# A change to a kernel

A Trainium2 kernel in raw Bass. Each change is traced through the code before it is run; then its result is given, and at the end why.

## The inputs

The reference program's inputs, by name, type and shape:

~~~text
x: float32 [2, 1024, 256]
ctx_1024: float32 [2, 77, 256]
L0_attn_g1: float32 [256]
L0_attn_Wq: float32 [1024, 256]
L0_attn_Wkv: float32 [128, 256]
L0_attn_Wout: float32 [256, 1024]
L0_attn_g2: float32 [256]
L0_xattn_W_q: float32 [256, 256]
L0_xattn_b_q: float32 [256]
L0_xattn_W_k: float32 [256, 256]
L0_xattn_b_k: float32 [256]
L0_xattn_W_v: float32 [256, 256]
L0_xattn_b_v: float32 [256]
L0_xattn_W_out: float32 [256, 256]
L0_xattn_b_out: float32 [256]
L0_ffn_w_router: float32 [256, 4]
L0_ffn_w_v: float32 [4, 256, 2048]
L0_ffn_w_proj: float32 [4, 1024, 256]
~~~

## The kernel

This version passes the check below. Parts that the changes do not touch are left out, as marked.

~~~python
from contextlib import ExitStack
import concourse.bass as bass
from concourse import mybir
F32 = mybir.dt.float32
F32R = mybir.dt.float32r
I32 = mybir.dt.int32
ACT = mybir.ActivationFunctionType
ALU = mybir.AluOpType
AX = mybir.AxisListType
P = 128
BATCH, SEQ, DIM = 2, 1024, 256
TOKENS = BATCH * SEQ
TILES = TOKENS // P
TPB = SEQ // P
CH = DIM // P
HEADS, DH = 16, 64
GROUPS = 4
HPG = HEADS // GROUPS
QKV = HEADS * DH + 2 * DH
NQ = 3
QB = QKV // NQ
HPB = QB // DH
CTX, CPAD = 77, 80
XH, XD = 16, 16
HK = XH * CPAD
HKC = HK // P
SB = 4 * CPAD
EXP, HID = 4, 1024
SORTED = TOKENS // P + EXP - 1
ROW = DIM + 1
EPS = 1e-5
SIM_SCALE = 16.0
NEG = -1e30
RING = 4
KV = TPB + 2
XS = 4
WB = 3
STAGES = [
    ("xattn_out", 0, -3, 0.00), ("heads_out", 3, -1, 0.02), ("z2_turn", 0, -2, 0.04),
    ("q_turn", 0, 1, 0.06), ("q_turn", 1, 1, 0.09), ("out_turn", 0, -1, 0.12), ("out_turn", 1, -1, 0.14),
    ("x2_logits", 0, -3, 0.15), ("q_turn", 2, 1, 0.17), ("norm_x", 0, 2, 0.19),
    ("q_turn", 3, 1, 0.21), ("q_turn", 4, 1, 0.23),
    ("heads_out", 0, 0, 0.26), ("out_proj", 0, -1, 0.27), ("z_turn", 0, 2, 0.30),
    ("scores", 0, -2, 0.33), ("scores", 1, -2, 0.37), ("xa_norm", 0, -1, 0.39),
    ("scores", 2, -2, 0.41), ("scores", 3, -2, 0.45),
    ("qkv", 0, 2, 0.48), ("x1_stats", 0, -1, 0.50), ("heads_out", 1, 0, 0.51), ("qkv", 1, 2, 0.53),
    ("probs_exp", 0, -2, 0.55), ("qkv", 2, 2, 0.57), ("z2_norm", 0, -1, 0.59), ("qkv_squares", 0, 2, 0.61),
    ("probs_sum", 0, -2, 0.63), ("qkv_sums", 0, 2, 0.66), ("probs_norm", 0, -2, 0.69),
    ("heads_out", 2, 0, 0.76), ("q_norm", 0, 2, 0.80), ("probs_turn", 0, -2, 0.83),
    ("q_high", 0, 2, 0.86), ("probs_turn", 1, -2, 0.88), ("q_low", 0, 2, 0.92), ("probs_turn", 2, -2, 0.94),
]
READER = {
    "z_turn": ["act"], "qkv": ["act"] * 3, "q_turn": ["act", "dve", "act", "dve", "act"],
    "heads_out": ["dve"] * 4, "out_turn": ["act"] * 2, "out_proj": ["dve"], "z2_turn": ["act"],
    "scores": ["dve"] * 4, "probs_turn": ["act", "dve", "act"], "xattn_out": ["dve"],
}
LN = 4
AHEAD = 3
LATER = {"pe": 0, "dve": 2, "act": 3, "pool": 3}
IDLE_POSITIONS = 8
FIRST_SLOT, LAST_SLOT = -2, TILES - 1 + 3
def plan_steps():
    steps, start = [], []
    for t in range(TILES):
        for g in range(GROUPS):
            start.append(len(steps))
            steps += [(t, g, j) for j in range(t % TPB + 1)]
    start.append(len(steps))
    return steps, start
def plan_side(start, freed):
    positions, side = [], []
    counts = {e: sum(1 for q, _ in freed if q == e) for e in ("act", "dve")}
    for slot in range(FIRST_SLOT, LAST_SLOT + 1):
        if 0 <= slot < TILES:
            ks = list(range(start[GROUPS * slot], start[GROUPS * (slot + 1)]))
        else:
            ks = [None] * IDLE_POSITIONS
        here = [[] for _ in ks]
        for name, part, shift, at in sorted(STAGES, key=lambda s: s[3]):
            t = slot + shift
            if not 0 <= t < TILES:
                continue
            job = None
            if name in READER:
                e = READER[name][part]
                counts[e] += 1
                job = len(freed)
                freed.append((e, counts[e]))
            here[int(at * len(ks))].append((name, part, t, job))
        positions += ks
        side += here
    return positions, side
def build(nc, x, wqkv_t, wout_t, g1, g2, ctx_t, xwq, xwk_t, xwv_t, xwout_t, biases, xbout,
          wr_t, w_v, w_proj, out):
    steps, group_start = plan_steps()
    N_STEPS = len(steps)
    setup = [("kv", m) for m in range(4)]
    for b in range(BATCH):
        setup += [("g", b, c, n) for c in range(CH) for n in range(4)]
        setup += [("bias", b, n) for n in range(4)]
        setup += [("v", b, n) for n in range(HKC)]
    freed = []
    for s in setup:
        e = "dve" if s[0] == "kv" else "act"
        freed.append((e, 1 + sum(1 for q, _ in freed if q == e)))
    positions, side = plan_side(group_start, freed)
    group_end = {group_start[n + 1] - 1: n for n in range(len(group_start) - 1)}
    job_of = {(name, part, t): job for here in side for name, part, t, job in here}
    N_SIDE = len(freed)
    x_rows = x.rearrange("(t p) d -> p t d", p=P)
    with ExitStack() as keep:
        def sem(name):
            return keep.enter_context(nc.semaphore(name))
        def sb(ctx, name, shape, dt=F32):
            return ctx.enter_context(nc.sbuf_tensor(name, shape, dt))
        under = ExitStack()
        fz = sb(under, "fz", [P, DIM])
        fzh = sb(under, "fzh", [P, CH, P], F32R)
        fzl = sb(under, "fzl", [P, CH, P], F32R)
        gate = sb(under, "gate", [P, 2, HID])
        hT = sb(under, "hT", [P, HID // P, P])
        under.close()
        xall = sb(keep, "xall", [P, TILES, ROW])
        ident = sb(keep, "ident", [P, P])
        half = sb(keep, "half", [P, HEADS + 2])
        logits = sb(keep, "logits", [P, TILES, EXP])
        pos_i = sb(keep, "pos_i", [P, TILES], I32)
        expert_i = sb(keep, "expert_i", [P, SORTED + 1], I32)
        tri = sb(keep, "tri", [P, P])
        ones = sb(keep, "ones", [P, P])
        pad_row = sb(keep, "pad_row", [P, ROW])
        idnum = sb(keep, "idnum", [P, TILES], I32)
        early = ExitStack()
        wqkv = sb(early, "wqkv", [P, CH, QKV])
        wout = sb(early, "wout", [P, HEADS * DH // P, DIM])
        g1c = sb(early, "g1c", [P, CH])
        g2b = sb(early, "g2b", [P, DIM])
        boutb = sb(early, "boutb", [P, DIM])
        wrb = sb(early, "wrb", [P, EXP, DIM])
        G = [sb(early, f"G{b}", [P, CH, HK]) for b in range(BATCH)]
        BI = [sb(early, f"BI{b}", [P, HK], F32R) for b in range(BATCH)]
        VP = [sb(early, f"VP{b}", [P, HKC, DIM]) for b in range(BATCH)]
        pick = sb(early, "pick", [P, P], F32R)
        stat = sb(early, "stat", [P, TILES, 6])
        mv = sb(early, "mv", [P, TILES, 2])
        rin = sb(early, "rin", [P, TILES])
        rstd = sb(early, "rstd", [P, TILES])
        floor = sb(early, "floor", [P, HEADS + 2])
        rn = sb(early, "rn", [P, HEADS + 2])
        temp = ExitStack()
# ... lines 151 to 157 left out
        kvT = sb(temp, "kvT", [P, 4, BATCH, CPAD])
        own = sb(temp, "own", [P, 8, CPAD])
        kbd = sb(temp, "kbd", [P, CH, 8, CPAD])
        vbd = sb(temp, "vbd", [P, CH, 8, CPAD])
# ... lines 162 to 230 left out
        S = [keep.enter_context(nc.psum_tensor(f"S{n}", [P, 512], F32)) for n in range(AHEAD)]
        O = [keep.enter_context(nc.psum_tensor(f"O{n}", [P, 512], F32)) for n in range(2)]
        W = [keep.enter_context(nc.psum_tensor(f"W{n}", [P, 512], F32)) for n in range(WB)]
        HT = [W[2], S[2]]
        sorted_rows = nc.dram_tensor("sorted_rows", [SORTED * P, ROW], F32, kind="Internal").ap()
# ... lines 236 to 320 left out
        def freed_wait(eng, job):
            if job >= WB:
                who, n = freed[job - WB]
                eng.wait_ge(act_freed if who == "act" else dve_freed, n)
        def store(pool, n):
            pool.wait_ge(res_ready, n + 1)
            pool.indirect_dma_start(out=out, out_offset=bass.IndirectOffsetOnAxis(
                ap=xs[:, n % XS, DIM:ROW].bitcast(I32), axis=0), in_=res[:, n % 2, :], in_offset=None,
                bounds_check=TOKENS - 1, oob_is_err=False).then_inc(stored[n % 2], 16)
        def program(engine):
            for n in range(len(positions) + LATER[engine]):
                k = positions[n] if n < len(positions) else None
                m = n - LATER[engine]
                yield k, side[m] if m >= 0 else []
        def freed_count(name, part, t):
            return freed[job_of[name, part, t]][1]
        def job_count(name, part, t):
            return job_of[name, part, t] + 1
        @block.sync
        def _(sp):
            for b in range(BATCH):
                sp.dma_start(xall[:, b * TPB:(b + 1) * TPB, 0:DIM], x_rows[:, b * TPB:(b + 1) * TPB, :])\
                    .then_inc(x_in[b], 16)
            sp.dma_start(wk[:], xwk_t.rearrange("(c p) n -> p c n", p=P)).then_inc(wk_in, 16)
            sp.dma_start(wv[:], xwv_t.rearrange("(c p) n -> p c n", p=P)).then_inc(wk_in, 16)
            sp.dma_start(ctxs[:], ctx_t.rearrange("(c p) n -> p c n", p=P)).then_inc(wk_in, 16)
            sp.dma_start(bcol[:], biases).then_inc(wk_in, 16)
            sp.dma_start(wq2[:], xwq.rearrange("(c p) n -> p c n", p=P)).then_inc(wk_in, 16)
            sp.dma_start(wo2[:], xwout_t.rearrange("(c p) n -> p c n", p=P)).then_inc(wk_in, 16)
            sp.dma_start(wout[:], wout_t.rearrange("(c p) n -> p c n", p=P)).then_inc(wo_in, 16)
            sp.wait_ge(consts, 14)
            for n in range(SORTED):
                sp.dma_start(sorted_rows[n * P:(n + 1) * P, :], pad_row[:]).then_inc(pad_out, 16)
            sp.wait_ge(logit_ready, TILES)
            sp.wait_ge(act_done, 1)
            sp.wait_ge(pe_done, 1)
            for n in range(EXP * CH):
                e, c = n // CH, n % CH
                if n >= 2:
                    sp.wait_ge(wlo_ready, n - 1)
                sp.dma_start(raw[:, n % 2, :], w_v[e, c * P:(c + 1) * P, :]).then_inc(raw_in[n % 2], 16)
                if c == 0:
                    sp.dma_start(wps[:, e], w_proj[e].rearrange("(c p) n -> p c n", p=P)).then_inc(ffn_w, 16)
            sp.wait_ge(scattered, 16 * TILES)
            for n in range(SORTED):
                if n >= XS:
                    sp.wait_ge(stored[(n - XS) % 2], 16 * ((n - XS) // 2 + 1))
                sp.dma_start(xs[:, n % XS, :], sorted_rows[n * P:(n + 1) * P, :]).then_inc(xs_in[n % XS], 16)
        @block.gpsimd
        def _(pool):
            nc.gpsimd.memset(ident[:], 0.0).then_inc(consts, 1)
            nc.gpsimd.memset(tri[:], 1.0).then_inc(consts, 1)
            nc.gpsimd.memset(own[:], 1.0).then_inc(consts, 1)
            nc.gpsimd.memset(rowm[:], 0.0).then_inc(consts, 1)
            nc.gpsimd.memset(half[:], -0.5).then_inc(consts, 1)
# ... lines 376 to 381 left out
            nc.gpsimd.affine_select(out=tri[:], in_=tri[:], compare_op=ALU.is_gt, fill=0.0, base=0,
                                    pattern=[[1, P]], channel_multiplier=-1).then_inc(consts, 1)
            nc.gpsimd.affine_select(out=own[:], in_=own[:], compare_op=ALU.is_ge, fill=0.0, base=0,
                                    pattern=[[-XD, 8], [0, CPAD]], channel_multiplier=1).then_inc(own_ok, 1)
            for n in range(2):
                nc.gpsimd.affine_select(out=rowm[:, n:n + 1], in_=rowm[:, n:n + 1], compare_op=ALU.not_equal,
                                        fill=1.0, base=-n, pattern=[[0, 1]], channel_multiplier=1).then_inc(consts, 1)
            pool.wait_ge(own_ok, 1)
            nc.gpsimd.affine_select(out=own[:], in_=own[:], compare_op=ALU.is_ge, fill=0.0, base=XD - 1,
                                    pattern=[[XD, 8], [0, CPAD]], channel_multiplier=-1).then_inc(own_ok, 1)
            nc.gpsimd.iota(xall[:, :, DIM:ROW].bitcast(I32), pattern=[[P, TILES], [0, 1]], base=0,
# ... lines 393 to 399 left out
            pool.wait_ge(rows_in, 48)
            nc.gpsimd.partition_broadcast(g2b[:], g2b[0:1, :]).then_inc(spread, 1)
            nc.gpsimd.partition_broadcast(boutb[:], boutb[0:1, :]).then_inc(spread, 1)
            nc.gpsimd.partition_broadcast(wrb[:].rearrange("p e n -> p (e n)"),
                                          wrb[0:1].rearrange("p e n -> p (e n)")).then_inc(spread, 1)
            pool.wait_ge(stats_in, 1)
            nc.gpsimd.tensor_tensor(rstd[:], rin[:], half[:, 0:TILES], ALU.pow).then_inc(rstd_ok, 1)
            n_root = 0
            def root():
                nonlocal n_root
                n_root += 1
                pool.wait_ge(ln_step, n_root)
                if n_root > LN:
                    pool.wait_ge(ln_step, n_root)
                nc.gpsimd.tensor_tensor(rs2[:, n_root % LN, :], ri2[:, n_root % LN, :], half[:, 0:1], ALU.pow).then_inc(ln_root, 1)
            for k, stages in program("pool"):
                if k is not None and steps[k][2] == steps[k][0] % TPB:
                    pool.wait_ge(p_ready, k + 1)
                    blk = pr[:, k % RING, :].rearrange("p (h q) -> p h q", h=HPG)
                    nc.gpsimd.affine_select(out=blk, in_=blk, compare_op=ALU.is_ge, fill=0.0, base=0,
                                            pattern=[[0, HPG], [1, P]], channel_multiplier=-1).then_inc(masked, 1)
                for name, part, t, job in stages:
                    if name == "qkv_sums":
                        pool.wait_ge(ssc_ready, t + 1)
                        if t >= 1:
                            pool.wait_ge(qn_ready, t)
                        nc.gpsimd.tensor_tensor(rn[:, 0:HEADS + 1], ssc[:, 0:HEADS + 1], half[:, 0:HEADS + 1],
                                                ALU.pow).then_inc(rn_ready, 1)
                    elif name == "q_low":
                        pool.wait_ge(qhi_ready, t + 1)
                        pool.wait_ge(qlo_ready, t + 1)
                        if t >= KV:
                            pool.wait_ge(pv_done, group_start[GROUPS * TPB * ((t - KV) // TPB + 1)])
                        vs = t % KV
                        nc.gpsimd.tensor_copy(vhi[:, vs, 0:DH], qhl[:, HEADS + 1, 0, :].bitcast(F32)).then_inc(v_ready, 1)
                        nc.gpsimd.tensor_copy(vlo[:, vs, 0:DH], qhl[:, HEADS + 1, 1, :].bitcast(F32)).then_inc(v_ready, 1)
                    elif name == "out_proj":
                        root()
                    elif name == "xa_norm":
                        pool.wait_ge(xa_ready, t + 1)
                        nc.gpsimd.tensor_tensor(xa[:], xa[:], g2b[:], ALU.mult).then_inc(xa_step, 1)
                        pool.wait_ge(xa_step, t + 1)
                        nc.gpsimd.tensor_tensor(xall[:, t, 0:DIM], xall[:, t, 0:DIM], xa[:], ALU.add)\
                            .then_inc(x1_ready, 1)
                    elif name == "x1_stats":
                        root()
                    elif name == "z2_norm":
                        pool.wait_ge(z2_ready, t + 1)
                        nc.gpsimd.tensor_tensor(xall[:, t, 0:DIM], xall[:, t, 0:DIM], boutb[:], ALU.add)\
                            .then_inc(x1b_ready, 1)
                    elif name == "probs_norm":
                        pool.wait_ge(rsm_ready, t + 1)
                        nc.gpsimd.tensor_tensor(sc[:], sc[:], rsm[:].unsqueeze(2).broadcast_to([P, XH, CPAD]),
                                                ALU.mult).then_inc(pn_ready, 1)
                    elif name == "xattn_out":
                        root()
            pool.wait_ge(pad_out, 16 * SORTED)
            pool.wait_ge(x2_ready, TILES)
            pool.wait_ge(logit_ready, TILES)
            nc.gpsimd.iota(tnum_i[:], pattern=[[1, SORTED + 1]], base=0, channel_multiplier=0).then_inc(tile_num, 1)
            pool.wait_ge(pos_ready, 1)
            for t in range(TILES):
                pool.indirect_dma_start(out=sorted_rows, out_offset=bass.IndirectOffsetOnAxis(ap=pos_i[:, t:t + 1], axis=0),
                                        in_=xall[:, t, :], in_offset=None).then_inc(scattered, 16)
            for n in range(SORTED):
                pool.wait_ge(f_step, n + 1)
                nc.gpsimd.tensor_tensor(frs[:], fri[:], half[:, 0:1], ALU.pow).then_inc(f_root, 1)
                if n >= 2:
                    store(pool, n - 2)
            store(pool, SORTED - 2)
            store(pool, SORTED - 1)
            for n in range(2):
                pool.wait_ge(stored[n], 16 * ((SORTED - n + 1) // 2))
        @block.scalar
        def _(act):
            carried = set()
            def carry_off(G_):
                if G_ in carried or (G_ == len(group_start) - 2 and False):
                    return
                carried.add(G_)
                act.wait_ge(pv_done, group_start[G_ + 1])
                if G_ >= 2:
                    act.wait_ge(rl_ready, G_ - 1)
                nc.scalar.copy(oT[0:DH + 1, G_ % 2, :], O[G_ % 2][0:DH + 1, :]).then_inc(ot_ready, 1)
            act.dma_start(wqkv[:], wqkv_t.rearrange("(c p) n -> p c n", p=P)).then_inc(w_in, 16)
            act.dma_start(g1c[:], g1).then_inc(w_in, 16)
            for job, s in enumerate(setup):
                if s[0] == "kv":
                    continue
                act.wait_ge(side_ready, job + 1)
                w = W[job % WB]
                if s[0] == "g":
                    _, b, c, n = s
                    nc.scalar.copy(G[b][:, c, n * SB:(n + 1) * SB], w[:, 0:SB]).then_inc(act_freed, 1)
                elif s[0] == "bias":
                    _, b, n = s
                    if b > 0 and n == 0:
                        act.wait_ge(bias_step, 5 * b)
                    nc.scalar.copy(braw[:, n * SB:(n + 1) * SB], w[:, 0:SB]).then_inc(act_freed, 1)
                else:
                    _, b, n = s
                    nc.scalar.copy(VP[b][:, n, :], w[:, 0:DIM]).then_inc(act_freed, 1)
            seen_last = False
            for k, stages in program("act"):
                seen_last = seen_last or k == N_STEPS - 1
                if k is not None:
                    act.wait_ge(s_ready, k + 1)
                    if k >= RING:
                        act.wait_ge(pl_ready, k - RING + 1)
                    nc.scalar.activation(pr[:, k % RING, :], S[k % AHEAD][:], ACT.Exp, scale=SIM_SCALE)\
                        .then_inc(p_ready, 1)
                    if k - AHEAD in group_end:
                        carry_off(group_end[k - AHEAD])
                for name, part, t, job in stages:
                    if name == "z_turn":
                        act.wait_ge(side_ready, job + 1)
                        if t >= 1:
                            act.wait_ge(side_ready, job_count("qkv", 2, t - 1))
                        nc.scalar.copy(zT[:].rearrange("p c n -> p (c n)"), W[job % WB][:, 0:DIM]).then_inc(act_freed, 1)
                    elif name == "qkv":
                        act.wait_ge(side_ready, job + 1)
                        if t >= 1 and part == 0:
                            act.wait_ge(qn_ready, t)
                            act.wait_ge(sq_ready, t)
                        nc.scalar.copy(qraw[:, part * QB:(part + 1) * QB], W[job % WB][:, 0:QB]).then_inc(act_freed, 1)
                    elif name == "qkv_squares":
                        act.wait_ge(act_freed, freed_count("qkv", 2, t))
                        if t >= 1:
                            act.wait_ge(ss_ready, t)
                        nc.scalar.activation(sq[:], qraw[:], ACT.Square).then_inc(sq_ready, 1)
                    elif name == "q_high":
                        act.wait_ge(qn_ready, t + 1)
                        if t >= 1:
                            act.wait_ge(side_ready, job_count("q_turn", 4, t - 1))
                            act.wait_ge(v_ready, 2 * t)
                            act.wait_ge(kdup_ready, 2 * t)
                        nc.scalar.copy(qhl[:, :, 0, :], qn[:]).then_inc(qhi_ready, 1)
                    elif name == "q_turn" and part in (0, 2):
                        act.wait_ge(side_ready, job + 1)
                        if t >= 2:
                            act.wait_ge(s_ready, group_start[GROUPS * (t - 1)])
                        nc.scalar.copy(qT[t % 2][:, 4 * part:4 * part + 4, :].rearrange("p h q -> p (h q)"),
                                       W[job % WB][:]).then_inc(act_freed, 1)
                    elif name == "q_turn" and part == 4:
                        act.wait_ge(side_ready, job + 1)
                        if t >= KV:
                            act.wait_ge(s_ready, group_start[GROUPS * TPB * ((t - KV) // TPB + 1)])
                        nc.scalar.copy(kT[:, t % KV].rearrange("p a k -> p (a k)"), W[job % WB][:, 0:2 * P])\
                            .then_inc(act_freed, 1)
                    elif name == "out_turn":
                        act.wait_ge(side_ready, job + 1)
                        if t >= 1 and part == 0:
                            act.wait_ge(side_ready, job_count("out_proj", 0, t - 1))
                        nc.scalar.copy(onT[:, 4 * part:4 * part + 4, :].rearrange("p c q -> p (c q)"), W[job % WB][:])\
                            .then_inc(act_freed, 1)
                    elif name == "z2_turn":
                        act.wait_ge(side_ready, job + 1)
                        if t >= 1:
                            act.wait_ge(side_ready, job_count("scores", 3, t - 1))
                        nc.scalar.copy(z2T[:].rearrange("p c n -> p (c n)"), W[job % WB][:, 0:DIM]).then_inc(act_freed, 1)
                    elif name == "probs_exp":
                        act.wait_ge(sc_ready, t + 1)
                        nc.scalar.activation(sc[:], sc[:], ACT.Exp).then_inc(pe_ready, 1)
                    elif name == "probs_turn" and part != 1:
                        act.wait_ge(side_ready, job + 1)
                        if t >= 1 and part == 0:
                            act.wait_ge(side_ready, job_count("xattn_out", 0, t - 1))
                        c = min(4, HKC - 4 * part)
                        nc.scalar.copy(pT[:, 4 * part:4 * part + c, :].rearrange("p c q -> p (c q)"),
                                       W[job % WB][:, 0:c * P]).then_inc(act_freed, 1)
                if k is None and seen_last:
                    for e in sorted(group_end):
                        if e > N_STEPS - 1 - AHEAD and group_end[e] not in carried:
                            carry_off(group_end[e])
            act.wait_ge(act_freed, max(n for e, n in freed if e == "act"))
            act.wait_ge(pe_ready, TILES)
            act.wait_ge(qhi_ready, TILES)
            act.sem_inc(act_done, 1)
            for n in range(EXP * CH):
                act.wait_ge(raw_in[n % 2], 16 * (n // 2 + 1))
                nc.scalar.copy(whi[:, n // CH, n % CH, :], raw[:, n % 2, :]).then_inc(whi_ready, 1)
            def rows_high(n):
                act.wait_ge(f_turn, n + 1)
                if n >= 1:
                    act.wait_ge(up_ready, 2 * n)
                nc.scalar.copy(fzh[:].rearrange("p c n -> p (c n)"), W[0][:, 0:DIM]).then_inc(fzh_ready, 1)
            def hidden_out(n):
                for c in range(2):
                    act.wait_ge(h_turned, 2 * n + c + 1)
                    if n >= 1 and c == 0:
                        act.wait_ge(down_ready, n)
                    nc.scalar.copy(hT[:, 4 * c:4 * c + 4, :].rearrange("p c q -> p (c q)"), HT[c][:]).then_inc(hT_ready, 1)
            rows_high(0)
            for n in range(SORTED):
                act.wait_ge(up_ready, 2 * n + 1)
                if n >= 2:
                    act.wait_ge(h_turned, 2 * (n - 1))
                for c in range(2):
                    nc.scalar.activation(gate[:, n % 2, c * 512:(c + 1) * 512], S[c][:], ACT.Silu).then_inc(gate_ready, 1)
                if n + 1 < SORTED:
                    rows_high(n + 1)
                if n >= 1:
                    hidden_out(n - 1)
            hidden_out(SORTED - 1)
        @block.vector
        def _(dve):
            n_ln = 0
            n_used = 0
            n_self = 0
            def own_step(ins):
                nonlocal n_self
                n_self += 1
                ins.then_inc(ln_self, 1)
                dve.wait_ge(ln_self, n_self)
            def root_of(src):
                nonlocal n_ln
                n_ln += 1
                n = n_ln % LN
                own_step(nc.vector.bn_stats(st2[:], src))
                own_step(nc.vector.bn_aggr(mv2[:, n, :], st2[:]))
                if n_ln > LN:
                    dve.wait_ge(ln_root, n_ln - LN)
                nc.vector.tensor_scalar(ri2[:, n, :], mv2[:, n, 1:2], EPS, None, ALU.add).then_inc(ln_step, 1)
            def normed(out_, src):
                nonlocal n_used
                n_used += 1
                dve.wait_ge(ln_root, n_used)
                return nc.vector.tensor_scalar(out_, src, mv2[:, n_used % LN, 0:1], rs2[:, n_used % LN, :],
                                               ALU.subtract, ALU.mult)
            nc.vector.memset(floor[:, 0:HEADS], 3.90625e-27).then_inc(dconst, 1)
            nc.vector.memset(floor[:, HEADS:HEADS + 2], 1e-24).then_inc(dconst, 1)
            nc.vector.memset(rn[:], 1.0).then_inc(dconst, 1)
            nc.vector.memset(kvT[:], 0.0).then_inc(dconst, 1)
            nc.vector.memset(braw[:], 0.0).then_inc(dconst, 1)
            dve.wait_ge(dconst, 5)
            for t in range(TILES):
                dve.wait_ge(x_in[t // TPB], 16)
                nc.vector.bn_stats(stat[:, t, :], xall[:, t, 0:DIM]).then_inc(stats_ok, 1)
            for t in range(TILES):
                dve.wait_ge(stats_ok, t + 1)
                nc.vector.bn_aggr(mv[:, t, :], stat[:, t, :]).then_inc(stats_ok, 1)
            dve.wait_ge(stats_ok, 2 * TILES)
            nc.vector.tensor_scalar(rin[:], mv[:, :, 1], 1.0 + EPS, EPS * EPS, ALU.mult, ALU.add).then_inc(stats_in, 1)
            dve.wait_ge(w_in, 32)
            for c in range(CH):
                nc.vector.tensor_scalar(wqkv[:, c, :], wqkv[:, c, :], g1c[:, c:c + 1], None, ALU.mult).then_inc(wq_scaled, 1)
            dve.wait_ge(wk_in, 16 * 6)
            for m in range(CH):
                nc.vector.tensor_copy(bqb[:, m, :], bcol[:, 0, m:m + 1].broadcast_to([P, P])).then_inc(bd_ready, 1)
            for m in range(4):
                dve.wait_ge(side_ready, m + 1)
                src = W[m % WB][:, 0:BATCH * CTX].rearrange("p (b k) -> p b k", b=BATCH)
                nc.vector.tensor_scalar(kvT[:, m, :, 0:CTX], src, bcol[:, 1 + m // CH, m % CH:m % CH + 1],
                                        0.25 if m < CH else 1.0, ALU.add, ALU.mult).then_inc(dve_freed, 1)
            dve.wait_ge(dve_freed, 4)
            dve.wait_ge(own_ok, 2)
            dve.wait_ge(consts, 14)
            for b in range(BATCH):
                if b > 0:
                    dve.wait_ge(side_ready, 4 + 22 * b)
                for m in range(CH):
                    for dst, src in ((kbd, m), (vbd, CH + m)):
                        nc.vector.tensor_tensor(dst[:, m], own[:], kvT[:, src, b, :].unsqueeze(1).broadcast_to([P, 8, CPAD]),
                                                ALU.mult).then_inc(bd_ready, 1)
                dve.wait_ge(act_freed, 22 * b + 12)
# ... lines 665 to 670 left out
                dve.wait_ge(bias_step, 5 * b + 3)
                nc.vector.tensor_scalar(blo[:], blo[:], rowm[:, 1:2], None, ALU.mult).then_inc(bias_step, 1)
                dve.wait_ge(bias_step, 5 * b + 4)
                nc.vector.scalar_tensor_tensor(out=BI[b][:], in0=bhi[:].bitcast(F32), scalar=rowm[:, 0:1], in1=blo[:],
                                               op0=ALU.mult, op1=ALU.add).then_inc(bias_step, 1)
            nc.vector.tensor_scalar(pick[:], ones[:], rowm[:, 0:1], rowm[:, 1:2], ALU.mult, ALU.add).then_inc(bias_step, 1)
            dve.wait_ge(bias_step, 5 * BATCH + 1)
            dve.wait_ge(side_ready, len(setup))
            dve.wait_ge(act_freed, len(setup) - 4)
            nc.vector.memset(vhi[:, :, DH:DH + 2].bitcast(F32), 1.0).then_inc(dconst, 1)
            nc.vector.memset(vlo[:, :, DH:DH + 2].bitcast(F32), 0.0).then_inc(dconst, 1)
            dve.wait_ge(rstd_ok, 1)
            diag = 0
            for k, stages in program("dve"):
                if k is not None:
                    t, _, j = steps[k]
                    if j == t % TPB:
# ... lines 688 to 695 left out
                    nc.vector.tensor_tensor(pl[:, k % RING, :], pr[:, k % RING, :], ph[:, k % RING, :].bitcast(F32),
                                            ALU.subtract).then_inc(pl_ready, 1)
                for name, part, t, job in stages:
                    if name == "norm_x":
                        if t >= 2:
# ... lines 701 to 703 left out
                    elif name == "qkv_sums":
                        dve.wait_ge(sq_ready, t + 1)
                        if t >= 1:
                            dve.wait_ge(ssc_ready, t)
                        nc.vector.tensor_reduce(ss[:], sq[:].rearrange("p (h d) -> p h d", d=DH), AX.X, ALU.add)\
                            .then_inc(ss_ready, 1)
                        dve.wait_ge(ss_ready, t + 1)
                        if t >= 1:
                            dve.wait_ge(rn_ready, t)
                        nc.vector.tensor_tensor(ssc[:], ss[:], floor[:], ALU.max).then_inc(ssc_ready, 1)
                    elif name == "q_norm":
                        dve.wait_ge(rn_ready, t + 1)
# ... lines 716 to 721 left out
                    elif name == "q_low":
# ... lines 723 to 726 left out
                        for n in range(2):
                            nc.vector.tensor_copy(kdup[:, n], qhl[:, HEADS, n, :].bitcast(F32).unsqueeze(1).broadcast_to([P, 2, DH]))\
                                .then_inc(kdup_ready, 1)
                    elif name == "q_turn" and part in (1, 3):
                        dve.wait_ge(side_ready, job + 1)
                        if t >= 2:
                            dve.wait_ge(s_ready, group_start[GROUPS * (t - 1)])
                        nc.vector.tensor_copy(qT[t % 2][:, 4 * part:4 * part + 4, :].rearrange("p h q -> p (h q)"),
                                              W[job % WB][:]).then_inc(dve_freed, 1)
                    elif name == "probs_turn" and part == 1:
                        dve.wait_ge(side_ready, job + 1)
                        nc.vector.tensor_copy(pT[:, 4:8, :].rearrange("p c q -> p (c q)"), W[job % WB][:]).then_inc(dve_freed, 1)
                    elif name == "heads_out":
                        dve.wait_ge(side_ready, job + 1)
                        src = W[job % WB][:, 0:HPG * (DH + 1)].rearrange("p (h d) -> p h d", d=DH + 1)
                        nc.vector.reciprocal(rl[:], src[:, :, DH]).then_inc(rl_ready, 1)
                        dve.wait_ge(rl_ready, GROUPS * t + part + 1)
                        if t >= 2 and part == 0:
                            dve.wait_ge(side_ready, job_count("out_turn", 1, t - 2))
                        nc.vector.tensor_tensor(
# ... lines 747 to 767 left out
                    elif name == "scores":
                        dve.wait_ge(side_ready, job + 1)
                        if t >= 1 and part == 0:
                            dve.wait_ge(side_ready, job_count("probs_turn", 2, t - 1))
                        src = W[job % WB][:, 0:SB].rearrange("p (h k) -> p h k", k=CPAD)
                        nc.vector.tensor_reduce(mx[:, 4 * part:4 * part + 4], src, AX.X, ALU.max).then_inc(mx_ready, 1)
                        dve.wait_ge(mx_ready, 4 * t + part + 1)
                        nc.vector.tensor_tensor(sc[:, 4 * part:4 * part + 4, :], src,
# ... lines 776 to 780 left out
                    elif name == "probs_sum":
                        dve.wait_ge(pe_ready, t + 1)
                        nc.vector.tensor_reduce(sm[:], sc[:], AX.X, ALU.add).then_inc(sm_ready, 1)
                        dve.wait_ge(sm_ready, t + 1)
                        if t >= 1:
                            dve.wait_ge(pn_ready, t)
                        nc.vector.reciprocal(rsm[:], sm[:]).then_inc(rsm_ready, 1)
                    elif name == "xattn_out":
                        dve.wait_ge(side_ready, job + 1)
                        dve.wait_ge(x1b_ready, t + 1)
                        nc.vector.tensor_tensor(xall[:, t, 0:DIM], xall[:, t, 0:DIM], W[job % WB][:, 0:DIM], ALU.add)\
                            .then_inc(dve_freed, 1)
                        dve.wait_ge(dve_freed, freed[job][1])
                        dve.sem_inc(x2_ready, 1)
                        root_of(xall[:, t, 0:DIM])
                    elif name == "x2_logits":
                        normed(z3[:], xall[:, t, 0:DIM]).then_inc(z3_ready, 1)
                        dve.wait_ge(z3_ready, t + 1)
                        for e in range(EXP):
                            last = nc.vector.tensor_tensor_reduce(junk[:], z3[:], wrb[:, e, :], 1.0, 0.0, ALU.mult, ALU.add,
                                                                  logits[:, t, e:e + 1])
                            own_step(last)
                        dve.sem_inc(logit_ready, 1)
            n_r = 0
            def r(ins):
                nonlocal n_r
                n_r += 1
                ins.then_inc(route, 1)
                dve.wait_ge(route, n_r)
            dve.wait_ge(act_done, 1)
            dve.wait_ge(pe_done, 1)
            r(nc.vector.tensor_reduce(best[:], logits[:], AX.X, ALU.max))
            r(nc.vector.tensor_tensor(eq[:], logits[:], best[:].unsqueeze(2).broadcast_to([P, TILES, EXP]), ALU.is_equal))
            r(nc.vector.memset(left[:], 1.0))
# ... lines 815 to 818 left out
            N_OH = n_r
# ... lines 820 to 823 left out
            for t in range(TILES):
                r(nc.vector.tensor_tensor(base[:, t + 1, :], base[:, t, :], tot[:, t, :], ALU.add))
            r(nc.vector.tensor_scalar(cnt_i[:], base[:, TILES, :], float(P - 1), None, ALU.add))
            r(nc.vector.tensor_scalar(cnt_s[:], cnt_i[:], 7, None, ALU.arith_shift_right))
            r(nc.vector.tensor_copy(cnt_f[:], cnt_s[:]))
            r(nc.vector.memset(end[:, 0:1], 0.0))
            for e in range(EXP):
                r(nc.vector.tensor_tensor(end[:, e + 1:e + 2], end[:, e:e + 1], cnt_f[:, e:e + 1], ALU.add))
            r(nc.vector.tensor_scalar(off[:], end[:, 0:EXP], float(P), None, ALU.mult))
            r(nc.vector.tensor_tensor(rank[:], base[:, 0:TILES, :], W[0][:, 0:TILES * EXP].rearrange("p (t e) -> p t e", e=EXP), ALU.add))
            r(nc.vector.tensor_tensor(rank[:], rank[:], off[:].unsqueeze(1).broadcast_to([P, TILES, EXP]), ALU.add))
            r(nc.vector.tensor_tensor(rank[:], rank[:], oh[:], ALU.mult))
            r(nc.vector.tensor_reduce(posf[:], rank[:], AX.X, ALU.add))
            nc.vector.tensor_copy(pos_i[:], posf[:]).then_inc(pos_ready, 1)
            dve.wait_ge(tile_num, 1)
            r(nc.vector.tensor_copy(tnum[:], tnum_i[:]))
            r(nc.vector.tensor_scalar(ecmp[:], tnum[:], end[:, 1:2], None, ALU.is_ge))
            for e in range(1, EXP - 1):
                r(nc.vector.scalar_tensor_tensor(out=ecmp[:], in0=tnum[:], scalar=end[:, e + 1:e + 2], in1=ecmp[:],
                                                 op0=ALU.is_ge, op1=ALU.add))
            r(nc.vector.tensor_copy(expert_i[:], ecmp[:]))
            assert n_r == ROUTE_STEPS
            n_f = 0
            def f(ins):
                nonlocal n_f
                n_f += 1
                ins.then_inc(f_self, 1)
                dve.wait_ge(f_self, n_f)
# ... lines 852 to 855 left out
            def norm_rows(n):
                src = xs[:, n % XS, 0:DIM]
                dve.wait_ge(xs_in[n % XS], 16 * (n // XS + 1))
                f(nc.vector.bn_stats(fst[:], src))
                f(nc.vector.bn_aggr(fmv[:], fst[:]))
                nc.vector.tensor_scalar(fri[:], fmv[:, 1:2], EPS, None, ALU.add).then_inc(f_step, 1)
                dve.wait_ge(f_root, n + 1)
                if n >= 1:
                    dve.wait_ge(f_turn, n)
                nc.vector.tensor_scalar(fz[:], src, fmv[:, 0:1], frs[:], ALU.subtract, ALU.mult).then_inc(fz_ready, 1)
            def rows_low(n):
                dve.wait_ge(fzh_ready, n + 1)
                nc.vector.tensor_tensor(fzl[:].rearrange("p c n -> p (c n)"), W[0][:, 0:DIM],
                                        fzh[:].rearrange("p c n -> p (c n)").bitcast(F32), ALU.subtract)\
                    .then_inc(fzT_ready, 1)
            def add_rows(n):
                dve.wait_ge(down_ready, n + 1)
                if n >= 2:
                    dve.wait_ge(stored[n % 2], 16 * (n // 2))
                nc.vector.tensor_tensor(res[:, n % 2, :], xs[:, n % XS, 0:DIM], W[1][:, 0:DIM], ALU.add)\
                    .then_inc(res_ready, 1)
            norm_rows(0)
# ... lines 878 to 892 left out
        def _(pe):
            pe.wait_ge(wk_in, 16 * 6)
            pe.wait_ge(consts, 14)
            for job, s in enumerate(setup):
                freed_wait(pe, job)
                w = W[job % WB]
# ... lines 899 to 925 left out
            def scores_of(k):
                t, g, j = steps[k]
                if k >= AHEAD:
                    pe.wait_ge(p_ready, k - AHEAD + 1)
                if g == 0 and j == 0:
                    pe.wait_ge(act_freed, freed_count("q_turn", 4, t))
                    pe.wait_ge(dve_freed, freed_count("q_turn", 3, t))
                ks = (t - t % TPB + j) % KV
                q = qT[t % 2][:, HPG * g:HPG * (g + 1), :].rearrange("p h q -> p (h q)")
                nc.tensor.matmul(S[k % AHEAD][:], kT[:, ks, 0, :], q, start=True, stop=False)
                nc.tensor.matmul(S[k % AHEAD][:], kT[:, ks, 1, :], q, start=False, stop=True).then_inc(s_ready, 1)
            def values_of(k):
                t, g, j = steps[k]
                G_ = GROUPS * t + g
                o = O[G_ % 2][0:DH + 1, :]
                if j == 0:
                    if G_ >= 2:
                        pe.wait_ge(ot_ready, G_ - 1)
                    if g == 0:
                        pe.wait_ge(v_ready, 2 * (t + 1))
                vs = (t - t % TPB + j) % KV
                last = j == t % TPB
                pe.wait_ge(ph_ready, k + 1)
                nc.tensor.matmul(o, vhi[:, vs, 0:DH + 1], ph[:, k % RING, :], start=j == 0, stop=False)
                nc.tensor.matmul(o, vlo[:, vs, 0:DH + 1], ph[:, k % RING, :], start=False, stop=False)
                pe.wait_ge(pl_ready, k + 1)
                nc.tensor.matmul(o, vhi[:, vs, 0:DH + 1], pl[:, k % RING, :], start=False, stop=last).then_inc(pv_done, 1)
            for k, stages in program("pe"):
                if k == 0:
                    for n in range(AHEAD):
                        scores_of(n)
                if k is not None:
                    values_of(k)
                    if k + AHEAD < N_STEPS:
                        scores_of(k + AHEAD)
                for name, part, t, job in stages:
                    b = t // TPB
                    if name == "z_turn":
# ... lines 964 to 984 left out
                    elif name == "heads_out":
                        pe.wait_ge(ot_ready, GROUPS * t + part + 1)
                        freed_wait(pe, job)
                        for h in range(HPG):
                            mm = nc.tensor.transpose(W[job % WB][:, h * (DH + 1):(h + 1) * (DH + 1)],
                                                     oT[0:DH + 1, (GROUPS * t + part) % 2, h * P:(h + 1) * P],
                                                     ident[0:DH + 1, 0:DH + 1])
                        mm.then_inc(side_ready, 1)
# ... lines 993 to 1011 left out
                    elif name == "scores":
                        pe.wait_ge(act_freed, freed_count("z2_turn", 0, t))
                        freed_wait(pe, job)
                        w = W[job % WB][:, 0:SB]
                        nc.tensor.matmul(w, pick[:], BI[b][:, part * SB:(part + 1) * SB], start=True, stop=False)
                        for c in range(CH):
                            mm = nc.tensor.matmul(w, z2T[:, c, :], G[b][:, c, part * SB:(part + 1) * SB],
                                                  start=False, stop=c == CH - 1)
                        mm.then_inc(side_ready, 1)
                    elif name == "probs_turn":
# ... lines 1022 to 1044 left out
            def turn_rows(n):
                pe.wait_ge(fz_ready, n + 1)
                if n >= 1:
                    pe.wait_ge(fzT_ready, n)
                for c in range(CH):
                    mm = nc.tensor.transpose(W[0][:, c * P:(c + 1) * P], fz[:, c * P:(c + 1) * P], ident[:])
                mm.then_inc(f_turn, 1)
            def up(n):
# ... lines 1053 to 1056 left out
                for part, banks in ((0, S[0:2]), (1, O)):
                    for q in range(2):
                        if n >= 1:
                            pe.wait_ge(gate_ready if part == 0 else h_ready, 2 * (n - 1) + q + 1)
                        for m, (rows, w, c) in enumerate(passes):
                            at = expert * (CH * 2 * HID) + (c * 2 * HID + part * HID + q * 512)
                            mm = nc.tensor.matmul(banks[q][:], rows[:, c, :], w[:, bass.ds(at, 512)],
                                                  start=m == 0, stop=m == len(passes) - 1)
                    mm.then_inc(up_ready, 1)
                return expert
            def turn_hidden(n):
                pe.wait_ge(h_ready, 2 * n + 2)
                for q in range(2):
                    if n >= 1:
                        pe.wait_ge(hT_ready, 2 * (n - 1) + q + 1)
                    for c in range(4):
                        mm = nc.tensor.transpose(HT[q][:, c * P:(c + 1) * P],
                                                 gate[:, n % 2, (4 * q + c) * P:(4 * q + c + 1) * P], ident[:])
                    mm.then_inc(h_turned, 1)
            def down(n, expert):
                if n >= 1:
                    pe.wait_ge(res_ready, n)
                flat = wps[:].rearrange("p e c n -> p (e c n)")
                for c in range(HID // P):
                    if c % 4 == 0:
                        pe.wait_ge(hT_ready, 2 * n + c // 4 + 1)
                    at = expert * (HID // P * DIM) + c * DIM
                    mm = nc.tensor.matmul(W[1][:, 0:DIM], hT[:, c, :], flat[:, bass.ds(at, DIM)],
                                          start=c == 0, stop=c == HID // P - 1)
                mm.then_inc(down_ready, 1)
            turn_rows(0)
            before = None
            for n in range(SORTED):
                expert = up(n)
# ... lines 1091 to 1098 left out
ONEHOT_STEPS = 10
ROUTE_STEPS = 46
def kernel(**inputs):
# ... lines 1102 to 1122 left out
    }
    nc = bacc.Bacc("TRN2", target_bir_lowering=False, num_devices=1)
    args, feed = {}, {}
    for name, a in arrays.items():
        a = np.ascontiguousarray(a)
        feed[f"in_{name}"] = a
        args[name] = nc.dram_tensor(f"in_{name}", a.shape, mybir.dt.from_np(a.dtype), kind="ExternalInput").ap()
    out = nc.dram_tensor("out_0", (TOKENS, DIM), F32, kind="ExternalOutput").ap()
    build(nc, out=out, **args)
    r = run_bass_kernel_spmd(nc, [feed], core_ids=[0])
    return r.results[0]["out_0"].reshape(BATCH, SEQ, DIM)
~~~

## The check

Each version is built for the chip and then run in the instruction-level simulator with its race detector on. The run must end, and the outputs must be finite and agree with the reference within bounds. A version can fail by a data race, a semaphore race, a deadlock, NaN or inf, wrong values, a read of memory that it has not written, or a refusal by the build. The simulator fills memory that was never written with NaN and refuses most reads of bytes that still belong to an earlier tile. The race detector takes semaphore waits and drains, with what follows from them, as order. Queue order serves between TensorE's matmuls and transposes, except in the row-tile case below; on another engine it does not order a compute instruction's write after an earlier compute instruction's read, whatever the distance. It also counts as data races, when nothing orders them, two engines on one PSUM bank and 32-partition quadrant, reads included; two matmuls from different row tiles of one tiling mode into one bank and quadrant; and two Pool instructions in which different Q7 cores both read or both write the same 16 partitions, the cores being counted from each operand's start partition. A wait on an engine's compute instruction covers its earlier compute instructions. Most reads of SBUF or PSUM bytes last written under another tensor's name are refused, padding included.

## Change 1, to the kernel above

~~~diff
--- before.py
+++ after.py
@@ -58,6 +58,7 @@
 AHEAD = 3
 LATER = {"pe": 0, "dve": 2, "act": 3, "pool": 3}
 IDLE_POSITIONS = 8
+MIN_POSITIONS = 20
 FIRST_SLOT, LAST_SLOT = -2, TILES - 1 + 3
 def plan_steps():
     steps, start = [], []
@@ -72,7 +73,10 @@
     counts = {e: sum(1 for q, _ in freed if q == e) for e in ("act", "dve")}
     for slot in range(FIRST_SLOT, LAST_SLOT + 1):
         if 0 <= slot < TILES:
-            ks = list(range(start[GROUPS * slot], start[GROUPS * (slot + 1)]))
+            own = range(start[GROUPS * slot], start[GROUPS * (slot + 1)])
+            ks = []
+            for n, k in enumerate(own):
+                ks += [k] + [None] * (max(len(own), MIN_POSITIONS) * (n + 1) // len(own) - len(ks) - 1)
         else:
             ks = [None] * IDLE_POSITIONS
         here = [[] for _ in ks]
~~~

### Trace

1. The diff, in order.
- Hunk 1 adds the constant `MIN_POSITIONS = 20`.
- Hunk 2 alters only the `ks` list of slots 0..15 in `plan_side`: `None` entries go between the step numbers so that a short tile gets 20 positions. `here = [[] for _ in ks]` and `int(at * len(ks))` then place stages in the longer list. The local name `own` here is a Python range, apart from the SBUF tensor `own` in `build`. No buffer, bank, shape or semaphore is added; what changes is each engine's interleaving of steps with stages.

2. The new lists by hand. Slot 0 has `steps` for t=0: 4 groups of 1, so `own` = 0..3.
- For n=0, `20*1//4 - 0 - 1` = 4 Nones; for n=1, 10-5-1 = 4; and so on.
- k=0,1,2,3 therefore sit at slot positions 0, 5, 10, 15.
- A middle tile, t=3 (16 steps), gets one extra None in four places. Tile 4 has 20 steps and gets none; tile 15 has 32 and gets none.
- Before, slot 0 had four positions, with k=3 at position 3.

3. Do the `None` positions break a `k` test? PE, DVE, ACT and Pool all guard with `k is not None`. On ACT, `if k is None and seen_last` needs k = N_STEPS-1 to have been seen, which comes at the end of the unpadded tile 15. No early final carry-off follows, so this closes.

4. Are job numbers still consistent? `freed` is appended in sorted `at` order within a slot, and each engine walks the same `side` lists in that order. `int(at*len)` is monotone in `at`, so PE's `side_ready` increments still follow job order. This closes too.

5. Is the lag `LATER["act"] = 3` still enough relative to the steps? At slot position p, ACT does the step there and then the stages of position p-3. Apart from the fallback loop at the end, carry-off of group G happens on ACT only at `if k - AHEAD in group_end: carry_off(...)`, that is, three *steps* after the group's end. `group_end` holds 0 -> 0 for tile 0, so `carry_off(0)` runs at k=3, now at slot position 15. Before reaching it, ACT must issue every stage of slot positions up to 14-3 = 11.

6. Among the stages there in slot 0:
- `("heads_out", 0, 0, 0.26)`: int(5.2) = 5, t=0.
- `("out_proj", 0, -1, 0.27)`: t=-1, skipped.
- `("z_turn", 0, 2, 0.30)`: position 6, t=2.
- `("qkv", 0, 2, 0.48)`: position 9.

Call the job of `heads_out` J; `z_turn` is J+1.

7. PE up to there. At position 0 it issues scores 0, 1, 2, values 0, score 3. At position 4 it has issued `q_turn` part 4 for t=1 (0.23*20 = 4.6). At position 5, `values_of(1)` needs `ph_ready` 2, which derives from ACT's k=1 at position 5; ACT has then finished only stages through position 1, so that is reachable. `scores_of(4)` waits for `q_turn` 3 and 4 of t=1, which DVE and ACT copy at their positions 6 and 7. PE already produced those jobs, so it proceeds.

8. PE then meets `heads_out`: `pe.wait_ge(ot_ready, GROUPS * t + part + 1)` = 1. The only increment of `ot_ready` is in `carry_off`. ACT, meanwhile, at position 9 reaches stage position 6: `z_turn`, `act.wait_ge(side_ready, job + 1)` = J+2. `side_ready` stands at J at most, because `heads_out` on PE ends with `mm.then_inc(side_ready, 1)`, which has not been issued. ACT cannot reach position 15.

9. Can anything else release either wait? The `z_turn` PE body is left out, but it lies later in PE's stream than the blocked `heads_out`. The printed `side_ready` increments sit in PE's program, where jobs follow in order. The fallback `carry_off` loop at the end of ACT is behind the same blocked wait. The Trainium skill says each engine has its own instruction stream, in which a wait holds what follows it. So PE waits for ACT's k=3, ACT waits for PE's job J+1, and neither moves.

10. Was this cycle absent before? With four positions, `heads_out` and `z_turn` both fell at position 1; ACT did position 1's stages at its position 4, after k=3 at position 3. `carry_off(0)` therefore came first. The padding reverses that order.

11. The remaining places: no operand, memory footprint or wait target is new, so build refusals and uninitialised reads are not suggested. Tiles 1 to 3 and 8 to 11 are padded as well, but slot 0 is met first. The cycle does not depend on timing, since both streams are fixed and both waits are unconditional. The forecast is a deadlock in slot 0, between PE's `heads_out` part 0 and ACT's `z_turn` for t=2.

Verdict before the run: it deadlocks (chance of passing: 2 in 100).

### Result

The version deadlocked.

~~~text
DeadlockException: Deadlock detected!
simulate(): machine quiescent with 15 timeline(s) still parked — deadlock:
  Core 0: ACT waits for PE, PE waits for ACT.
  Core 0: ACT is stuck at I-996 (EventSemaphore, just before kernel.py:522): side_ready (Sem110) is 66 and must be >= 68. PE I-6981 (Matmult, kernel.py:993) would add 1, but comes 4 instructions after I-6977, where PE is stuck; 381 more instructions would add to i
~~~

## Trying a fix

Step 8 found it: ACT's wait for `side_ready` 68 is `z_turn`'s J+2, 66 is J, and PE is stuck at I-6977, before `heads_out`'s increment at I-6981. The message is cut after that. `carry_off` must fall due `AHEAD` positions, not steps, after a group's end.

~~~diff
--- before.py
+++ after.py
@@ -505,5 +505,7 @@
                     nc.scalar.copy(VP[b][:, n, :], w[:, 0:DIM]).then_inc(act_freed, 1)
             seen_last = False
+            walked = [None] * AHEAD
             for k, stages in program("act"):
+                walked.append(k)
                 seen_last = seen_last or k == N_STEPS - 1
                 if k is not None:
@@ -513,6 +515,6 @@
                     nc.scalar.activation(pr[:, k % RING, :], S[k % AHEAD][:], ACT.Exp, scale=SIM_SCALE)\
                         .then_inc(p_ready, 1)
-                    if k - AHEAD in group_end:
-                        carry_off(group_end[k - AHEAD])
+                if walked[-1 - AHEAD] in group_end:
+                    carry_off(group_end[walked[-1 - AHEAD]])
                 for name, part, t, job in stages:
                     if name == "z_turn":
~~~

Group 0 ends at position 0, so ACT carries it off at position 3, before `z_turn` at position 9. In every padded tile the carry-off now precedes the stages that follow a group's end, and its `pv_done` wait needs PE only up to that end. Unpadded tiles keep their order, and `carried` prevents repeats. The remaining risk is an ordering in left-out lines that rested on the old interleaving of steps and stages. Chance of passing: 88 in 100.

The patched version passed the check.

The run confirms the deadlock is gone; the patched version was not run on a chip. The patch cures the fault and keeps `MIN_POSITIONS = 20`, giving up no part of the padding. "must fall due `AHEAD` positions" is too strong: for group 0, any point on ACT after step 0 and before position 9's stages would break this cycle. "Unpadded tiles keep their order" does not hold at the borders between padded and unpadded tiles: one `None` follows the end of tile 3's last group, so that group is now carried off at tile 4's second step instead of its third. The tail's `if e > N_STEPS - 1 - AHEAD` still counts steps, harmlessly: it serves the last group after its last step.

## Why change 1 failed

The rule comes from the code: in an in-order stream, an action that releases another engine must not stand behind a wait which that engine can meet only after the release. Before the change the short tiles' steps filled consecutive positions, so a lag of three steps was also one of three positions. The Trainium skill, "Debugging Trainium Hangs", lists unsatisfiable semaphore waits as a cause of hangs, so a chip would hang too.

The trace in hindsight. Step 5 decided it: the carry-off lag counts steps while the stage lag counts positions. Steps 8 and 9 closed the cycle, and step 10 names what protected the original. Step 8's claim that `ot_ready` is raised only in `carry_off` rests on the printed lines; the message does not name that semaphore. The failing run did not reach the later padded slots of step 11; the patched version ran through them and passed.

To carry over. When padding is put into a schedule shared by several in-order engines, find the lags that are counted in different units and recheck the order that they give: an action delayed by steps can fall behind a stage wait delayed by positions, and that wait may depend on it.
